# A change to a kernel

A Trainium2 kernel in raw Bass. Each change is traced through the code before it is run; then its result is given, and at the end why.

## The inputs

From the reference program:

~~~python
kernel_name = 'mk_decoder_preln_d1_seqx_r4_4d487b'
~~~

The reference program's inputs, by name, type and shape:

~~~text
x: float32 [8, 256, 256]
ctx_1024: float32 [8, 256, 256]
itok_SxS2_0_2016: int32 [256, 256]
L0_attn_Wq: float32 [256, 256]
L0_attn_Wk: float32 [256, 256]
L0_attn_Wv: float32 [256, 256]
L0_attn_Wo: float32 [256, 256]
L0_attn_gw: float32 [1, 16]
L0_attn_sw: float32 [1, 16]
L0_xattn_igate_w: float32 [8, 768]
L0_xattn_igate_b: float32 [8]
L0_xattn_fgate_w: float32 [8, 768]
L0_xattn_fgate_b: float32 [8]
L0_xattn_rpe: float32 [2017, 256]
L0_xattn_ln_w: float32 [256]
L0_xattn_ln_b: float32 [256]
L0_ffn_rn_g: float32 [256]
L0_ffn_rn_b: float32 [256]
L0_ffn_router_w: float32 [8, 256]
L0_ffn_router_b: float32 [8]
L0_ffn_ln_g: float32 [8, 256]
L0_ffn_ln_b: float32 [8, 256]
L0_ffn_w1: float32 [8, 256, 1024]
L0_ffn_b1: float32 [8, 1024]
L0_ffn_w2: float32 [8, 1024, 256]
L0_ffn_b2: float32 [8, 256]
~~~

## The kernel

This version passes the check below. Parts that the changes do not touch are left out, as marked.

~~~python
from contextlib import ExitStack
import numpy as np
import concourse.bass as bass
from concourse import mybir
from concourse.bass import ds
F32 = mybir.dt.float32
I32 = mybir.dt.int32
ALU = mybir.AluOpType
ACT = mybir.ActivationFunctionType
AX = mybir.AxisListType.X
P = 128
B, S, D = 8, 256, 256
T = B * S // P
HA, DA = 16, 16
HX, DX = 8, 32
E, I = 8, 1024
KC = D // P
HC = HA // KC
XC = HX // KC
LN_EPS = 1e-5
MLSTM_EPS = 1e-6
C_ID, C_TRI, C_TRIREV, C_ONE, C_BLK = 0, 128, 256, 384, 512
C_HM16, C_HM32, C_IOTA = 640, 648, 652
C_TOK, C_CNT, C_TILE, C_RESET, C_PAR, C_CENT, C_PAD, C_W = 660, 676, 692, 732, 860, 862, 990, 999
NT = 2 * B * S // P + E * (P - 1) // P
ROW = D + 1 + E
NBLK = 257
GRP = 8
NBUF = 86
NPT, LAG = 4, 3
GG = 2
LEAD = 6
# ... lines 33 to 40 stand in the diff
QL = 16
def constants():
    c = np.zeros((P, C_W), np.float32)
    p = np.arange(P)
    c[:, C_ID:C_ID + P] = np.eye(P)
    c[:, C_TRI:C_TRI + P] = p[:, None] <= p[None, :]
    c[:, C_TRIREV:C_TRIREV + P] = p[:, None] >= P - 1 - p[None, :]
    c[:, C_ONE:C_ONE + P] = 1.0
    c[:, C_BLK:C_BLK + P] = p[:, None] // DA == p[None, :] // DA
    c[:, C_HM16:C_HM16 + HC] = p[:, None] // DA == np.arange(HC)[None, :]
    c[:, C_HM32:C_HM32 + XC] = p[:, None] // DX == np.arange(XC)[None, :]
    c[:, C_IOTA:C_IOTA + E] = np.arange(E)[None, :] - E
    c[:, C_TOK:C_TOK + T] = p[:, None] + P * np.arange(T)[None, :]
    c[:, C_CNT:C_CNT + T] = P * np.arange(T)[None, :]
    c[:, C_TILE:C_TILE + NT] = np.arange(NT)[None, :]
    c[:, C_RESET:C_RESET + E * T] = np.arange(E * T)[None, :] % T != 0
    c[:, C_PAR:C_PAR + 2] = p[:, None] // DA % 2 == np.arange(2)[None, :]
    c[:, C_CENT:C_CENT + P] = DX ** 0.5 * (np.eye(P) - (p[:, None] // DX == p[None, :] // DX) / DX)
    c[:, C_PAD] = B * S + p
    return c
def hop_layout(hops):
    h = np.asarray(hops)
    idx = np.empty((P, NBLK), np.int32)
    idx[:, 0] = h[S - 1, S - 1:P - 1:-1]
    for n in range(1, P):
        idx[:n, n] = h[n - 1, :n]
        idx[n:, n] = h[S - 1 - n, S - 1 - np.arange(n, P)]
    idx[:, P] = h[P - 1, :P]
    idx[:, P + 1:] = h[P:, :P].T
    return idx
class Chain:
    def __init__(self, eng, sem, base=0):
        self.eng, self.sem, self.n, self.base = eng, sem, 0, base
    def __call__(self, ins):
        self.n += 1
        ins.then_inc(self.sem, 1)
        self.eng.wait_ge(self.sem, self.base + self.n)
def build(nc, x_d, ctx_d, ctxr_d, idx_d, cst_d, wqT_d, wkT_d, wvT_d, woT_d, wk_d, gw_d, sw_d, wg_d, gb_d,
          rpe_d, lnw_d, lnb_d, rng_d, rnb_d, rw_d, rb_d, lg_d, lb_d, w1_d, b1_d, w2_d, b2_d, out_d):
    ctx = ExitStack()
    with ctx:
        early, late = ExitStack(), ExitStack()
        done_with = []
        stage = [early]
        def sem(name):
            h = stage[0].enter_context(nc.semaphore(name))
            if stage[0] is early:
                done_with.append(h)
            return h
        def prime(sp, *groups):
            for g in groups:
                for h in g:
                    sp.sem_inc(h, 1)
        def retire(sp):
            for h in done_with:
                sp.sem_clear(h)
        def sems(name, n=2):
            return [sem(f"{name}{k}") for k in range(n)]
        def sb(name, shape, dt=F32):
            return ctx.enter_context(nc.sbuf_tensor(name, shape, dt))
        cst = sb("cst", [P, C_W])
        ident = cst[:, C_ID:C_ID + P]
        tri = cst[:, C_TRI:C_TRI + P]
        trirev = cst[:, C_TRIREV:C_TRIREV + P]
        ones = cst[:, C_ONE:C_ONE + P]
        blkm = cst[:, C_BLK:C_BLK + P]
        hm16 = cst[:, C_HM16:C_HM16 + HC]
        hm32 = cst[:, C_HM32:C_HM32 + XC]
        par = cst[:, C_PAR:C_PAR + 2]
        cent = cst[:, C_CENT:C_CENT + P]
        X = sb("X", [P, T, D])
        QT = sb("QT", [P, KC, B, S])
        G = sb("G", [P, NBUF * D])
        KH, RING = G[:, 0:64 * D], G[:, 64 * D:NBUF * D]
        E1 = sb("E1", [P, 1024])
        U = sb("U", [P, U_W])
        eps_ap = sb("eps", [P, 2])
        pad_v = sb("pad_v", [P, 8])
        PET = sb("PET", [P, NPT, 512])
        GT = sb("GT", [P, 2, 2, HX, B])
        hopi = sb("hopi", [P, NBLK], I32)
        EX = sb("EX", [P, 2, HX * B])
        AT = sb("AT", [P, 2, HX * B])
        pswide = ctx.enter_context(nc.psum_tensor("ps", [P, 8 * 512], F32))
        psum = [pswide[:, k * 512:(k + 1) * 512] for k in range(8)]
        slots = sb("slots", [P, 2 * T], I32)
        tile_e = sb("tile_e", [P, NT], I32)
        rows_dram = nc.dram_tensor("slot_rows", [NT * P, ROW], F32).ap()
        class Carve:
            def __init__(self, t, size):
                self.t, self.at, self.size = t, 0, size
            def __call__(self, *shape):
                n = int(np.prod(shape))
                a = self.t[:, self.at:self.at + n]
                self.at += n
                assert self.at <= self.size, (self.at, self.size)
                names = [f"d{k}" for k in range(len(shape))]
                if len(shape) == 1:
                    return a
                kw = {k: s for k, s in zip(names, shape)}
                return a.rearrange(f"p ({' '.join(names)}) -> p {' '.join(names)}", **kw)
        def bank(k, *shape):
            n = int(np.prod(shape))
            a = psum[k][:, 0:n]
            if len(shape) == 1:
                return a
            names = [f"d{j}" for j in range(len(shape))]
            return a.rearrange(f"p ({' '.join(names)}) -> p {' '.join(names)}", **dict(zip(names, shape)))
        def passes(eng, step):
            with eng.Fori(0, B // 2 - 1) as i:
                step(i, False)
            step(B // 2 - 1, True)
        cu = Carve(U, U_W)
        ce = Carve(PET[:, :, :].rearrange("p a b -> p (a b)"), NPT * 512)
        wqT, wkT, woT = cu(KC, D), cu(KC, D), cu(KC, D)
        wvx = cu(KC, D + 2 * HA)
        wg6 = cu(6, 2 * HX)
        gbias = cu(2 * HX)
        gwc, swc, swb = cu(1), cu(1), cu(HC)
        lnbb = cu(D)
        xna = [ce(2, D) for _ in range(2)]
        xnT = [cu(KC, S) for _ in range(2)]
        qm = cu(2, KC, S)
        ql = [cu(KC, P) for _ in range(2)]
        kT = cu(KC, S)
        ktok = cu(D)
        v2 = [[cu(HA, 2 * DA) for _ in range(2)] for _ in range(2)]
        vx = [cu(2, D + 2 * HA) for _ in range(2)]
        am = [cu(KC, 4, 2, P) for _ in range(2)]
        sm = cu(KC, P)
        gcT = cu(KC, S)
        lgx = cu(2, HA, DA)
        att = cu(KC, S)
        xn2 = cu(2, D)
        cx = cu(2, D)
        cxT = cu(KC, S)
        st = [cu(2, 6) for _ in range(2)]
        mv = [cu(2, 2) for _ in range(2)]
        rstd = [cu(2) for _ in range(2)]
        st2, mv2, rstd2 = cu(2, 6), cu(2, 2), cu(2)
        eg = [cu(2, 2 * HA) for _ in range(2)]
        lgg = [cu(2, HA) for _ in range(2)]
        gc = [cu(2, HA) for _ in range(2)]
        coef = [cu(2, HA) for _ in range(2)]
# ... lines 185 to 191 stand in the diff
        ch_v, ch_a = sem("ch_v"), sem("ch_a")
        mv_r, rstd_r, xn_r, mv2_r, rstd2_r, xn2_r = (
            sem("mv_r"), sem("rstd_r"), sem("xn_r"), sem("mv2_r"), sem("rstd2_r"), sem("xn2_r"))
        cx_ld, xt_full, xt_r, ct_full, ct_r, qt_full, qt_r = (
            sem("cx_ld"), sem("xt_full"), sem("xt_r"), sem("ct_full"), sem("ct_r"), sem("qt_full"), sem("qt_r"))
        v_full, v_r, q_full, q_r, k_full, k_r, kk_full, kk_r = (
            sem("v_full"), sem("v_r"), sem("q_full"), sem("q_r"), sem("k_full"), sem("k_r"), sem("kk_full"), sem("kk_r"))
        eg_r, g_r, lg_r, cum_full, cl_r, gc_r, vp_r = (
            sem("eg_r"), sem("g_r"), sem("lg_r"), sem("cum_full"), sem("cl_r"), sem("gc_r"), sem("vp_r"))
        s_full, am_r, av_d, st_full, sm_r = sem("s_full"), sem("am_r"), sem("av_d"), sem("st_full"), sem("sm_r")
        lgx_r, gf_full, gcl_r, gct_r, att_r = sem("lgx_r"), sem("gf_full"), sem("gcl_r"), sem("gct_r"), sem("att_r")
        out_full, x1_r, gate_full, gate_r = sem("out_full"), sem("x1_r"), sem("gate_full"), sem("gate_r")
        NU = 4
# ... lines 205 to 216 stand in the diff
        with nc.Block() as block:
            @block.sync
            def _(sp):
                sp.dma_start(hopi[:, :], idx_d).then_inc(ld_idx, 16)
                sp.dma_start(X[:, 0:4], x_d[0:2].rearrange("b (c p) d -> p (b c) d", p=P)).then_inc(ld_x, 16)
                sp.dma_start(cst[:, :], cst_d).then_inc(ld_cst, 16)
                sp.dma_start(gwc, gw_d).then_inc(ld_s, 16)
                sp.dma_start(swc, sw_d).then_inc(ld_s, 16)
                sp.dma_start(wg6, wg_d.rearrange("(k p) n -> p k n", p=P)).then_inc(ld_g, 16)
                sp.dma_start(gbias, gb_d.partition_broadcast(P)).then_inc(ld_g, 16)
                sp.dma_start(lnbb, lnb_d.partition_broadcast(P)).then_inc(ld_lnb, 16)
                sp.dma_start(X[:, 4:T], x_d[2:B].rearrange("b (c p) d -> p (b c) d", p=P)).then_inc(ld_xr, 16)
                for b in range(B):
# ... lines 230 to 241 stand in the diff
                    if issued[0] < NFIRST:
                        pool.wait_ge(signal, count)
                        gathers(1)
                gathers(10)
                pool.wait_ge(ld_lnb, 16)
                for b in range(-1, B + 1):
                    new, now, old = b + 1 < B, 0 <= b < B, b >= 1
                    if new:
                        gather_behind(xt_full, b + 2)
                    if now:
                        gather_behind(s_full, 2 * b + 1)
                    if new:
                        gather_behind(v_full, 2 * b + 3)
                    if old:
                        gather_behind(out_full, b)
                    if new:
                        gather_behind(v_full, 2 * b + 4)
                    if now:
                        gather_behind(s_full, 2 * b + 2)
                        gather_behind(av_d, NU * b + 2)
                    if new:
                        gather_behind(q_full, b + 2)
                        gather_behind(k_full, b + 2)
# ... lines 265 to 271 stand in the diff
                    if new:
                        gather_behind(cum_full, b + 2)
                gathers(NFIRST)
            @block.tensor
            def _(pe):
                pe.wait_ge(ld_cst, 16)
                def fold_weights():
                    pe.wait_ge(ld_wk, 16)
                    pe.wait_ge(w_ready, 1)
                    for k in range(KC):
                        for o in range(KC):
                            mm = pe.matmul(bank(0, 512)[:, k * HA + o * HC:k * HA + (o + 1) * HC],
                                           wkN[:, o, k * P:(k + 1) * P], swb, start=True, stop=True)
                    mm.then_inc(w_full, 1)
                    pe.wait_ge(w_ready, 2)
                    pe.wait_ge(ld_w, 16 * 4)
                def turn(dst, src, done):
                    for k in range(KC):
                        for c in range(2):
                            mm = pe.transpose(dst[:, k, c * P:(c + 1) * P], src[:, c, k * P:(k + 1) * P], ident)
                    mm.then_inc(done, 1)
                def tokens_turned(b):
                    pe.wait_ge(xn_r, b + 1)
                    if b >= 3:
                        pe.wait_ge(gate_r, b - 2)
                    turn(bank(5, KC, S), xna[b % 2], xt_full)
                def context_turned(b):
                    pe.wait_ge(cx_ld, 16 * (b + 1))
                    pe.wait_ge(cl_r, min(b + 2, B))
                    turn(bank(7, KC, S), cx, ct_full)
                def queries_turned(b):
                    pe.wait_ge(xn2_r, b + 1)
                    pe.wait_ge(x1_r, b + 1)
                    turn(bank(6, KC, S), xn2, qt_full)
                def value(b, c):
                    if c == 0:
                        pe.wait_ge(xt_r, b + 1)
                    else:
                        pe.wait_ge(v_r, 2 * b + 1)
                    o = bank(5, 512)[:, 0:D + 2 * HA]
                    for k in range(KC):
                        mm = pe.matmul(o, xnT[b % 2][:, k, c * P:(c + 1) * P], wvx[:, k, :],
                                       start=(k == 0), stop=(k == KC - 1))
                    mm.then_inc(v_full, 1)
                def feature(b, o, w, done):
                    for j in range(KC):
                        for k in range(KC):
                            mm = pe.matmul(o[:, j, :], w[:, k, j * P:(j + 1) * P], xnT[b % 2][:, k, :],
                                           start=(k == 0), stop=(k == KC - 1))
                    mm.then_inc(done, 1)
                def query(b):
                    pe.wait_ge(v_r, 2 * b + 2)
                    feature(b, bank(5, KC, S), wqT, q_full)
                def key(b):
                    pe.wait_ge(xt_r, b + 1)
                    if b >= 1:
                        pe.wait_ge(sm_r, b)
                    feature(b, bank(7, KC, S), wkT, k_full)
                def key_tokens(b):
                    pe.wait_ge(k_r, b + 1)
                    for j in range(KC):
                        mm = pe.transpose(bank(7, KC, P)[:, j, :], kT[:, j, 0:P], ident)
                    mm.then_inc(kk_full, 1)
                def cum(b):
                    pe.wait_ge(lg_r, b + 1)
                    pe.wait_ge(kk_r, b + 1)
                    o = bank(7, 2, HA)
                    pe.matmul(o[:, 0, :], tri, lgg[b % 2][:, 0, :], start=True, stop=True)
                    pe.matmul(o[:, 1, :], ones, lgg[b % 2][:, 0, :], start=True, stop=False)
                    pe.matmul(o[:, 1, :], tri, lgg[b % 2][:, 1, :], start=False, stop=True).then_inc(cum_full, 1)
                def score(b, c):
                    if c == 0:
                        pe.wait_ge(q_r, b + 1)
                        pe.wait_ge(k_r, b + 1)
                    if b + c >= 1:
                        pe.wait_ge(am_r, NU * b + 2 * c)
                    for j in range(KC):
                        for g in range(4):
                            r = slice(32 * g, 32 * g + 32)
                            mm = pe.matmul(bank(g, KC, 2, P)[:, j], kT[r, j, c * P:(c + 1) * P],
# ... lines 352 to 452 left out
            def _(act):
# ... lines 454 to 485 left out
                for b in range(-1, B + 1):
# ... lines 487 to 493 left out
                    if now:
# ... lines 495 to 497 left out
                        nc.scalar.activation(lgx, lgg[b % 2].unsqueeze(3).to_broadcast([P, 2, HA, DA]), ACT.Copy) \
# ... lines 499 to 527 left out
            def _(dve):
# ... lines 529 to 536 left out
                def stats(b, st, mv, done):
                    spacer()
                    for c in range(2):
                        ins = nc.vector.bn_stats(st[:, c, :], X[:, 2 * b + c, :])
# ... lines 541 to 545 left out
                def norm(b, dst, mv, rstd, ready, done):
                    dve.wait_ge(ready, b + 1)
                    for c in range(2):
                        ins = nc.vector.tensor_scalar(dst[:, c, :], X[:, 2 * b + c, :], mv[:, c, 0:1], rstd[:, c:c + 1],
                                                      ALU.subtract, ALU.mult)
                    ins.then_inc(done, 1)
                def attended(b):
# ... lines 553 to 556 left out
                    nc.vector.scalar_tensor_tensor(att, gcT, 1e-6, bank(4, KC, S), ALU.add, ALU.mult) \
                        .then_inc(att_r, 1)
                def masked(b, n):
# ... lines 560 to 564 left out
                    nc.vector.tensor_tensor(am[c][:, j], s, tri.unsqueeze(1).unsqueeze(1).to_broadcast([P, 4, 2, P]),
                                            ALU.mult).then_inc(am_r, 1)
                def residual(b):
                    dve.wait_ge(out_full, b + 1)
                    xt = X[:, 2 * b:2 * b + 2, :]
                    nc.vector.tensor_tensor(xt, bank(6, 2, D), xt, ALU.add).then_inc(x1_r, 1)
                    dve.wait_ge(x1_r, b + 1)
                    stats(b, st2, mv2, mv2_r)
                def sigmoids(b):
                    u = b % 2
                    dve.wait_ge(eg_r, b + 1)
                    link(nc.vector.tensor_scalar(eg[u], eg[u], 1.0, None, ALU.add))
                    link(nc.vector.reciprocal(eg[u], eg[u]))
                    nc.vector.tensor_scalar(coef[u], eg[u][:, :, 0:HA], 1e-6, None, ALU.max).then_inc(g_r, 1)
                def gated_values(b):
# ... lines 580 to 583 left out
                    link(nc.vector.tensor_scalar(gc[u], gc[u], 1e-6, None, ALU.add))
                    link(nc.vector.reciprocal(eg[u][:, :, 0:HA], gc[u]))
                    link(nc.vector.tensor_tensor(coef[u], coef[u], eg[u][:, :, 0:HA], ALU.mult))
                    for c in range(2):
                        ins = nc.vector.tensor_tensor(packed(v2[u][c]),
                                                      vx[u][:, c, 0:D].rearrange("p (a s e) -> p a s e", s=2, e=DA),
                                                      coef[u][:, c, :].rearrange("p (a s) -> p a s", s=2).unsqueeze(3)
                                                      .to_broadcast([P, HA // 2, 2, DA]), ALU.mult)
                    ins.then_inc(vp_r, 1)
                def state(b):
                    dve.wait_ge(st_full, b + 1)
                    nc.vector.tensor_tensor(sm, bank(7, KC, P), blkm.unsqueeze(1).to_broadcast([P, KC, P]), ALU.mult) \
                        .then_inc(sm_r, 1)
                def gates(b):
                    dve.wait_ge(gate_full, b + 1)
                    for c in range(2):
                        o = GT[:, c, :, :, b:b + 1].rearrange("p g h o -> p (g h) o")
                        ins = nc.vector.tensor_tensor(o, bank(5, 2, 2 * HX)[:, c, :].unsqueeze(2), gbias.unsqueeze(2), ALU.add)
# ... lines 602 to 622 left out
                nc.vector.tensor_tensor(wg6[:, 2:4, :], wg6[:, 2:4, :], wg6[:, 4:6, :], ALU.add).then_inc(w_ready, 1)
# ... lines 624 to 649 left out
                        norm(b + 2, xna[b % 2], mv[b % 2], rstd[b % 2], rstd_r, xn_r)
                    if now:
                        clamp(gcT, bank(6, KC, S), gf_full, b + 1, gcl_r)
                    if new:
                        clamp(gc[(b + 1) % 2], bank(7, 2, HA), cum_full, b + 2, cl_r)
        KHf = U[:, 0:KH_W].rearrange("p (a h b n) -> p a h b n", a=2, h=HX, b=B)
        KHx = U[:, 0:KH_W].rearrange("p (a x n) -> p a x n", a=2, n=PITCH)
        QA = U[:, KH_W // 2:KH_W // 2 + 2 * QP * 128].rearrange("p (k n j t h b) -> p k n j t h b", k=2, n=QP, j=KC, t=2, h=XC)
        QB = [a.rearrange("p (n j h b) -> p n j h b", n=QL, j=KC, h=XC) for a in (E1[:, :], U[:, KH_W:KH_W + 1024])]
        R = HX * B
        r_t, r_l, r_F, r_a = [E1[0:R, k * S:(k + 1) * S] for k in range(4)]
        r_ml, r_M = U[0:R, KH_W:KH_W + S], U[0:R, KH_W + S:KH_W + 2 * S + P]
        r_rev, r_one = U[0:R, KH_W + 2 * S + P:KH_W + 2 * S + 2 * P], ones[0:R, 0:1].to_broadcast([R, S])
        m_dram = nc.dram_tensor("run_max", [R, S + P], F32).ap()
        q_v, q_a, side_cp, filled = sem("q_v"), sem("q_a"), sem("side_cp"), sem("filled")
        turned, prod = sem("turned"), sem("prod")
        pet_r, kh_cp = sems("pet_r"), sems("kh_cp")
        r_full, r_ch, r_ab, r_ln, r_am = sem("r_full"), sem("r_ch"), sem("r_ab"), sem("r_ln"), sem("r_am")
        ex_r, r_M_r, r_tt, r_dma, r_ach = sem("ex_r"), sem("r_M_r"), sem("r_tt"), sem("r_dma"), sem("r_ach")
        NPAIR = (NBLK + 1) // 2
        NGRP = (NBLK + GRP - 1) // GRP
        NPA, NPB = P // QP, (NBLK - P + QL - 1) // QL
        Q_CHAIN, Q_TURN, Q_FOUR = 4, 14, 24
        def tiles(q):
            return range(2 * q, min(2 * q + 2, NBLK))
        def gathered(n):
            g = n // GG
            return sum(16 * (min(NBLK, (k + 1) * GG) - k * GG) for k in range(g % NGS, g + 1, NGS))
        def turn_bank(q):
            return q % 3 if q < Q_FOUR else q % 4
        def turn_copy(copy, wait, q):
            wait(turned, q + 1)
            if q >= NPT:
                wait(prod, q - NPT + 1)
            w = len(tiles(q)) * KC * P
            copy(PET[:, q % NPT, 0:w], bank(turn_bank(q), 512)[:, 0:w]).then_inc(pet_r[q % 2], 1)
        def mixed(g):
            o = 512 * (4 + 2 * (g % 2))
            return pswide[:, o:o + 1024].rearrange("p (j t x n) -> p j t x n", j=KC, t=2, n=GRP)
        def mixed_out(g):
            return KHx[:, 0, :, g * GRP:(g + 1) * GRP].rearrange("p (j x) n -> p j x n", j=KC)
        def single(g):
            return bank(4 + 2 * (g % 2), HX * B, GRP)
        def piece_start(k):
            return k * QP if k < NPA else P + (k - NPA) * QL
        def piece_of(n):
            return n // QP if n < P else NPA + (n - P) // QL
        def query_sides(k, j):
            n0 = piece_start(k)
            if k >= NPA:
                n1 = min(n0 + QL, NBLK)
                return [(QB[(k - NPA) % 2][:, 0:n1 - n0, j], QT[:, j, :, n0 - 1:n1 - 1].rearrange("p b s -> p s b"))]
            out = QA[:, k % 2, :, j]
            low = QT[:, j, :, n0 - 1:n0 + QP - 1] if n0 else QT[:, j, :, 0:QP - 1]
            high = QT[:, j, :, S - 1 - n0:S - 1 - n0 - QP:-1]
            sides = [(out[:, 0 if n0 else 1:QP, 0], low.rearrange("p b s -> p s b")),
                     (out[:, :, 1], high.rearrange("p b s -> p s b"))]
            if n0 == 0:
                sides.append((out[:, 0:1, 0], QT[:, j, :, S - 1:S].rearrange("p b s -> p s b")))
            return sides
        def query_free(wait, k):
            if 2 <= k < NPA or k >= NPA + 2:
                wait(prod, piece_start(k - 1) // 2)
            if k == NPA:
                wait(r_dma, 16)
                wait(r_tt, 2)
        def piece_at(q):
            for k in range(2, NPA):
                if q == piece_start(k - 1) // 2 + LAG:
                    return [k]
            if q == piece_start(NPA) // 2 - 8:
                return [NPA, NPA + 1]
            for k in range(NPA + 2, NPA + NPB):
                if q == piece_start(k - 1) // 2 + LAG:
                    return [k]
            return []
        with nc.Block() as block:
            @block.sync
            def _(sp):
                sp.dma_start(rows_dram.rearrange("(n p) d -> p n d", p=P),
# ... lines 730 to 741 stand in the diff
                def turn(q):
                    n0 = 2 * q
                    pe.wait_ge(gat[n0 // GG % NGS], gathered(n0))
                    last = [p for p in range(q) if turn_bank(p) == turn_bank(q)]
                    if last:
                        pe.wait_ge(pet_r[last[-1] % 2], last[-1] // 2 + 1)
                    elif turn_bank(q) == 3:
                        pe.wait_ge(ex_r, 1)
                    o = bank(turn_bank(q), 2, KC, P)
                    for n in tiles(q):
                        src = rows_of(n)
                        for j in range(KC):
                            mm = pe.transpose(o[:, n % 2, j, :], src[:, j * P:(j + 1) * P], ident)
                    mm.then_inc(turned, 1)
                def products(q):
                    pe.wait_ge(pet_r[q % 2], q // 2 + 1)
                    g = 2 * q // GRP
                    if 2 * q % GRP == 0 and g >= 2:
                        pe.wait_ge(kh_cp[g % 2], g // 2)
                    pet = PET[:, q % NPT, :].rearrange("p (n j m) -> p n j m", n=2, j=KC)
                    for n in tiles(q):
                        k = piece_of(n)
                        if n == piece_start(k):
                            pe.wait_ge(q_v, k + 1)
                            pe.wait_ge(q_a, k + 1)
                        for j in range(KC):
                            if n >= P:
                                r = min(4, GRP - n % GRP)
                                o = single(g)[:, j * XC * B:(j + 1) * XC * B, n % GRP:n % GRP + r].rearrange("p x n -> p n x")
                                rhs = QB[(k - NPA) % 2][:, n - piece_start(k), j].rearrange("p h b -> p (h b)") \
                                    .unsqueeze(1).to_broadcast([P, r, XC * B])
                            else:
                                r = min(2, GRP - n % GRP)
                                o = mixed(g)[:, j, :, :, n % GRP:n % GRP + r].rearrange("p t x n -> p n t x")
                                rhs = QA[:, k % 2, n % QP, j].rearrange("p t h b -> p t (h b)").unsqueeze(1) \
                                    .to_broadcast([P, r, 2, XC * B])
                            mm = pe.matmul(o, pet[:, n % 2, j, :], rhs, start=True, stop=True, skip_group_check=True)
                    mm.then_inc(prod, 1)
                for g in range(2):
                    for c in range(2):
                        mm = pe.transpose(bank(3, 2, 2, P)[0:R, g, c, :], GT[:, c, g].rearrange("p h b -> p (h b)"), ident)
                mm.then_inc(r_full, 1)
                for q in range(NPAIR + LAG):
                    if q < NPAIR:
                        turn(q)
                    if q >= LAG:
                        products(q - LAG)
                    if q == Q_TURN:
                        pe.wait_ge(r_am, 1)
                        o = bank(3, 4, R)
                        pe.transpose(o[:, 0], r_a[:, 0:P], ident[0:R, 0:R])
                        pe.transpose(o[:, 1], r_rev, ident[0:R, 0:R]).then_inc(r_tt, 1)
                        pe.transpose(o[:, 2], r_ml[:, 0:P], ident[0:R, 0:R])
                        pe.transpose(o[:, 3], r_ml[:, P:S], ident[0:R, 0:R]).then_inc(r_tt, 1)
            @block.scalar
            def _(act):
                def query_piece(k):
                    query_free(act.wait_ge, k)
                    for out, src in query_sides(k, 1):
                        for h in range(XC):
                            ins = nc.scalar.activation(out[:, :, h], src, ACT.Copy, scale=hm32[:, h:h + 1])
                    ins.then_inc(q_a, 1)
                def copy(out, src):
                    return nc.scalar.activation(out, src, ACT.Copy)
                query_piece(0)
                act.wait_ge(r_full, 1)
                act.wait_ge(turned, NSPARE // 2)
                nc.scalar.activation(r_t, bank(3, 2, S)[0:R, 1, :], ACT.Abs).then_inc(r_ab, 1)
                act.wait_ge(r_ab, 1)
                nc.scalar.activation(r_l, r_t, ACT.Exp, scale=-1.0).then_inc(r_ach, 1)
                act.wait_ge(r_ach, 1)
                nc.scalar.activation(r_l, r_l, ACT.Ln, bias=ones[0:R, 0:1]).then_inc(r_ln, 1)
                query_piece(1)
                for q in range(NPAIR + LAG + 2):
                    if q < NPAIR and q % 2 == 0:
                        turn_copy(copy, act.wait_ge, q)
                    for k in piece_at(q):
                        query_piece(k)
                    if q == Q_TURN + 2:
                        act.wait_ge(r_tt, 2)
# ... lines 822 to 824 left out
                    if q >= 4 + LAG and (q - LAG) % 4 == 0 and g < NGRP:
                        act.wait_ge(prod, min((g + 1) * GRP, NBLK + 1) // 2)
                        if g < NMIX:
                            copy(mixed_out(g), mixed(g)[:, :, 1]).then_inc(side_cp, 1)
                        elif g % 2 == 0:
                            if g == NMIX:
                                copy(KHx[:, 0, :, P:P + 1], single(g)[:, :, 0:1])
                            w = min(GRP, NBLK - g * GRP)
                            copy(KHx[:, 1, :, g * GRP - P:g * GRP - P + w], single(g)[:, :, 0:w]).then_inc(kh_cp[g % 2], 1)
            @block.vector
            def _(dve):
                def query_piece(k):
                    query_free(dve.wait_ge, k)
                    for out, src in query_sides(k, 0):
                        n = out.shape[1]
                        ins = nc.vector.tensor_tensor(out, src.unsqueeze(2).to_broadcast([P, n, XC, B]),
                                                      hm32.unsqueeze(1).unsqueeze(3).to_broadcast([P, n, XC, B]), ALU.mult)
                    ins.then_inc(q_v, 1)
                def select(g):
                    dve.wait_ge(side_cp, g + 1)
                    for j in range(KC):
                        w = 1 if g == 0 else 0
                        n0 = g * GRP + w
                        ins = nc.vector.copy_predicated(mixed_out(g)[:, j, :, w:GRP],
                                                        tri.bitcast(I32)[:, n0 - 1:(g + 1) * GRP - 1].unsqueeze(1)
                                                        .to_broadcast([P, XC * B, GRP - w]),
# ... lines 851 to 856 left out
                for q in range(NPAIR + LAG + 2):
                    if q < NPAIR and q % 2 == 1:
# ... lines 859 to 861 left out
                    if q == Q_CHAIN:
# ... lines 863 to 865 left out
                        link(nc.vector.tensor_tensor_scan(r_F, r_one, r_t, 0.0, ALU.mult, ALU.add))
# ... lines 867 to 870 left out
                        nc.vector.tensor_tensor(r_ml, r_F, r_M[:, 0:S], ALU.add)
                        nc.vector.tensor_copy(r_rev, r_a[:, S - 1:P - 1:-1]).then_inc(r_am, 1)
                    g = (q - 4 - LAG) // 4
                    if q >= 4 + LAG and (q - LAG) % 4 == 0 and g < NGRP:
                        if g < NMIX:
                            select(g)
                        elif g % 2 == 1:
                            dve.wait_ge(prod, min((g + 1) * GRP, NBLK + 1) // 2)
# ... lines 879 to 885 left out
        co = Carve(G, NBUF * D)
# ... lines 887 to 896 left out
        m_ld, w_one, v1_one = sem("m_ld"), sem("m_w_one"), sem("m_v1_one")
        mx_ld, keys_full, mk_r, cent_full, v1_r = sems("m_mx_ld"), sem("m_keys_full"), sem("m_mk_r"), sem("m_cent_full"), sem("m_v1_r")
        nm_ld, far_add, D_r = sems("m_nm_ld", ND), sem("m_far_add"), sem("m_D_r")
        s_full, add_r, c_r, pv_full = sem("m_s_full"), sem("m_add_r"), sem("m_c_r"), sem("m_pv_full")
        hs_r, sq_r, var_r, inv_r, hn_r, w_r, x2_r = (
            sem("m_hs_r"), sem("m_sq_r"), sem("m_var_r"), sem("m_inv_r"), sem("m_hn_r"), sem("m_w_r"), sem("m_x2_r"))
        m_ch, m_ach, w_ch = sem("m_ch"), sem("m_ach"), sem("m_w_ch")
        NUNIT = KC * B
        with nc.Block() as block:
# ... lines 906 to 932 left out
            def _(pool):
# ... lines 934 to 939 left out
                def residual(b):
                    pool.wait_ge(hn_r, b + 1)
                    h = hn[b % 2].rearrange("p c h d -> p c (h d)")
                    nc.gpsimd.tensor_tensor(h, h, lnwb.unsqueeze(1).to_broadcast([P, 2, D]), ALU.mult).then_inc(w_r, 1)
                    pool.wait_ge(w_r, b + 1)
                    xt = X[:, 2 * b:2 * b + 2, :]
                    nc.gpsimd.tensor_tensor(xt, xt, h, ALU.add).then_inc(x2_r, 1)
# ... lines 947 to 953 left out
                nc.gpsimd.tensor_scalar(lnwb, lnwb, 1.0, None, ALU.add).then_inc(w_one, 1)
# ... lines 955 to 962 left out
            def _(pe):
# ... lines 964 to 993 left out
                def values(u):
# ... lines 995 to 1000 left out
                    for hh in range(XC):
                        h = j * XC + hh
                        v = [v1[b % 2][:, c, h, :].unsqueeze(1).to_broadcast([P, NREP, NVX]) for c in range(2)]
# ... lines 1004 to 1078 left out
            def _(dve):
                link = Chain(dve, m_ch)
                def add(u):
# ... lines 1082 to 1087 left out
                    nc.vector.tensor_tensor(tt[u % 2][:, :, 0:S].rearrange("p h (a s) -> p h a s", a=2),
                                            s[:, :, 0:S].rearrange("p h (a s) -> p h a s", a=2),
                                            KHf[:, :, hs4, b, 1:PITCH].rearrange("p a h s -> p h a s"), ALU.add)
                    nc.vector.tensor_tensor(tt[u % 2][:, :, S:S + P], s[:, :, S:S + P], KHf[:, 0, hs4, b, P - 1::-1], ALU.add) \
# ... lines 1092 to 1096 left out
                def spread(b):
# ... lines 1098 to 1101 left out
                    link(nc.vector.scalar_tensor_tensor(nrm[u], nrm[u], MLSTM_EPS, exv, ALU.add, ALU.max))
                    link(nc.vector.scalar_tensor_tensor(nrm[u], nrm[u], LN_EPS, nrm[u], ALU.mult, ALU.mult))
                    dve.wait_ge(sq_r, b + 1)
                    link(nc.vector.tensor_reduce(out=var[u].rearrange("p c h -> p (c h)"),
                                                 in_=sq.rearrange("p c h d -> p (c h) d"), op=ALU.add, axis=AX))
                    nc.vector.scalar_tensor_tensor(var[u], var[u], 1.0 / DX, nrm[u], ALU.mult, ALU.add).then_inc(var_r, 1)
                def scale(b):
# ... lines 1109 to 1112 left out
                    nc.vector.tensor_tensor(hn[u], hs[u][:, :, :, 0:DX], inv[u].unsqueeze(3).to_broadcast([P, 2, HX, DX]),
                                            ALU.mult).then_inc(hn_r, 1)
                link(nc.vector.tensor_scalar(EX[:, :, :], EX[:, :, :], MLSTM_EPS, None, ALU.add))
                for u in range(NUNIT):
                    add(u)
# ... lines 1118 to 1150 left out
        f_ld, f_w, f_rb = sem("f_ld"), sem("f_w"), sem("f_rb")
# ... lines 1152 to 1154 left out
        f_ch, f_ach, f_df, f_ex, f_cb = sem("f_ch"), sem("f_ach"), sem("f_df"), sem("f_ex"), sem("f_cb")
        f_ct, f_cc, f_bb, f_pk, f_ps, f_sl = sem("f_ct"), sem("f_cc"), sem("f_bb"), sem("f_pk"), sem("f_ps"), sem("f_sl")
        f_wt, f_sc, f_x, f_st = sem("f_wt"), sem("f_sc"), sem("f_x"), sem("f_st")
# ... lines 1158 to 1167 left out
        Z_full, h_r, w1_v, w1_a, U_full, gel_r, Y_full, y_r, put = counters = [
            sem(n) for n in ("Z_full", "h_r", "w1_v", "w1_a", "U_full", "gel_r", "Y_full", "y_r", "put")]
        z_ld, meta_ld, scat = sems("z_ld"), sems("meta_ld"), sem("scat")
# ... lines 1171 to 1184 left out
        with nc.Block() as block:
            @block.sync
            def _(sp):
# ... lines 1188 to 1196 left out
                sp.dma_start(out_d[0:B * S].rearrange("(t p) d -> p t d", p=P), X[:, :, :]).then_inc(f_st, 16)
                sp.dma_start(out_d[B * S:B * S + P], X[:, 0]).then_inc(f_st, 16)
# ... lines 1199 to 1266 left out
            def _(dve):
# ... lines 1268 to 1277 left out
                nc.vector.tensor_tensor(rbb, bank(7, E), rbb, ALU.add)
                FCHAIN = FS
                with dve.Fori(0, B // FS) as i:
                    link = Chain(dve, f_ch, FCHAIN * i)
                    def tokens(u, c):
                        return X[:, ds(2 * FS * i + 2 * u + c, 1)].rearrange("p o d -> p (o d)")
# ... lines 1284 to 1300 left out
                    for u in range(FS):
                        dve.wait_ge(FL_full[u], i + 1)
                        nc.vector.tensor_tensor(LG[:, ds(2 * FS * i + 2 * u, 2), :], bank(4 + u, 2, E),
                                                rbb.unsqueeze(1).to_broadcast([P, 2, E]), ALU.add).then_inc(FL_cp[u], 1)
# ... lines 1305 to 1308 left out
                iota = cst[:, C_IOTA:C_IOTA + E].unsqueeze(1).to_broadcast([P, T, E])
                def wide(a):
                    return a.unsqueeze(2).to_broadcast([P, T, E])
                src = LG
                for k, m in enumerate((M1, M2)):
# ... lines 1314 to 1318 left out
                    if k == 0:
                        link(nc.vector.tensor_scalar(LG2, OH[0], -3.0e38, None, ALU.mult))
                        link(nc.vector.tensor_tensor(LG2, LG2, LG, ALU.add))
                        src = LG2
                nc.vector.tensor_tensor(picked, OH[0], OH[1], ALU.add).then_inc(f_pk, 1)
# ... lines 1324 to 1326 left out
                link(nc.vector.tensor_tensor_scan(upto.rearrange("p e t -> p (e t)"), cst[:, C_RESET:C_RESET + E * T],
                                                  count.rearrange("p e t -> p (e t)"), 0.0, ALU.mult, ALU.add))
                link(nc.vector.tensor_tensor(over, upto[:, :, T - 1:T].to_broadcast([P, E, T]),
                                             cst[:, C_CNT:C_CNT + T].unsqueeze(1).to_broadcast([P, E, T]), ALU.is_gt))
                link(nc.vector.tensor_reduce(out=ntile, in_=over, op=ALU.add, axis=AX))
                link(nc.vector.tensor_tensor_scan(tile_end, ones[:, 0:E], ntile, 0.0, ALU.mult, ALU.add))
                link(nc.vector.tensor_tensor(open_, tile_end.unsqueeze(1).to_broadcast([P, NT, E]),
                                             cst[:, C_TILE:C_TILE + NT].unsqueeze(2).to_broadcast([P, NT, E]), ALU.is_le))
                link(nc.vector.tensor_reduce(out=tile_f, in_=open_, op=ALU.add, axis=AX))
                nc.vector.tensor_scalar(tile_e[:, :], tile_f, float(E - 1), None, ALU.min)
                link(nc.vector.tensor_tensor(base, tile_end, ntile, ALU.subtract))
                link(nc.vector.tensor_scalar(base, base, float(P), -1.0, ALU.mult, ALU.add))
                link(nc.vector.tensor_tensor(upto, upto, count, ALU.subtract))
                link(nc.vector.tensor_tensor(slot_of, upto.rearrange("p e t -> p t e"),
                                             base.unsqueeze(1).to_broadcast([P, T, E]), ALU.add))
                link(nc.vector.tensor_tensor(slot_of, bank(0, T, E), slot_of, ALU.add))
                for k in range(2):
                    link(nc.vector.tensor_tensor(EQ, OH[k], slot_of, ALU.mult))
                    link(nc.vector.tensor_reduce(out=slot_f[:, k * T:(k + 1) * T], in_=EQ, op=ALU.add, axis=AX))
                nc.vector.tensor_copy(slots[:, :], slot_f).then_inc(f_sl, 1)
                dve.wait_ge(f_ex, 1)
                link(nc.vector.tensor_scalar(PR, M2, 1.0, None, ALU.add))
# ... lines 1349 to 1352 left out
                nc.vector.tensor_tensor(comb, OH[0], OH[1], ALU.add).then_inc(f_cb, 1)
                dve.wait_ge(f_bb, 1)
                for t in range(0, T, 2):
                    ins = nc.vector.tensor_tensor(X[:, t:t + 2, :], bank(t // 2, 2, D), X[:, t:t + 2, :], ALU.add)
# ... lines 1357 to 1377 left out
            def _(pool):
                def step(n, u, i):
                    pool.wait_ge(y_r, done(n))
                    nc.gpsimd.tensor_tensor(pool_pad[:, 2 * u:2 * u + 1], ones[:, 0:1], ones[:, 1:2], ALU.mult)
                    pool.indirect_dma_start(out=out_d, out_offset=bass.IndirectOffsetOnAxis(ap=tok[:, u:u + 1], axis=0),
                                            in_=ysb[u], in_offset=None, bounds_check=B * S + P - 1, oob_is_err=True,
                                            compute_op=ALU.add).then_inc(scat, 16)
# ... lines 1385 to 1450 left out
            def _(dve):
# ... lines 1452 to 1459 left out
                def hidden(n, u, i):
# ... lines 1461 to 1463 left out
                    for k in range(KC):
                        ins = nc.vector.tensor_scalar(hT[u][:, k, :], bank(0, 2, KC, P)[:, u, k],
                                                      lgs[:, one(e), k], lbs[:, one(e), k], ALU.mult, ALU.add)
# ... lines 1467 to 1472 left out
                def step(n, u, i):
# ... lines 1474 to 1479 left out
                    nc.vector.tensor_scalar(tok[:, u:u + 1], meta[u][:, 0:1], 0.0, None, ALU.add)
# ... lines 1481 to 1484 left out
def kernel(**inputs):
# ... lines 1486 to 1506 left out
    args = [nc.dram_tensor(k, a.shape, mybir.dt.from_np(a.dtype), kind="ExternalInput").ap() for k, a in arrays.items()]
    out = nc.dram_tensor("out", (B * S + P, D), F32, kind="ExternalOutput").ap()
    build(nc, *args, out)
    return run_bass_kernel_spmd(nc, [arrays], core_ids=[0]).results[0]["out"][0:B * S].reshape(B, S, D)
~~~

## The check

Each version is built for the chip and then run in the instruction-level simulator with its race detector on. The run must end, and the outputs must be finite and agree with the reference within bounds. A version can fail by a data race, a semaphore race, a deadlock, NaN or inf, wrong values, a read of memory that it has not written, or a refusal by the build. The simulator fills memory that was never written with NaN and refuses most reads of bytes that still belong to an earlier tile.

## Change 1, to the kernel above

~~~diff
--- before.py
+++ after.py
@@ -33,8 +33,10 @@
 NMIX = P // GRP
 U_W = 17536
 NSPARE = 4
-NFIRST = NBUF + NSPARE
-NGS = NFIRST // GG
+NKEPT = 14
+NFULL = NBUF + NSPARE
+NFIRST = NFULL + NKEPT
+NGS = NFIRST // GG // 2
 PITCH = P + 1
 KH_W = 2 * HX * B * PITCH
 QP = 32
@@ -185,7 +187,8 @@
         wkN = am[0].rearrange("p a b c d -> p (a b c d)")[:, 0:KC * D].rearrange("p (k n) -> p k n", k=KC)
         sp_on = ctx.enter_context(nc.semaphore("sp_on"))
         gat = [ctx.enter_context(nc.semaphore(f"gathered{k}")) for k in range(NGS)]
-        ld_lnb = sem("ld_lnb")
+        ld_lnb, x_fin, x_ld, x_st = sem("ld_lnb"), sem("x_fin"), sem("x_ld"), sem("x_st")
+        kept_dram = nc.dram_tensor("tokens_kept", [NKEPT * P, D], F32).ap().rearrange("(t p) d -> p t d", p=P)
         ld_idx, ld_cst, ld_x, ld_xr, ld_w = sem("ld_idx"), sem("ld_cst"), sem("ld_x"), sem("ld_xr"), sem("ld_w")
         ld_wk, ld_s, ld_g = sem("ld_wk"), sem("ld_s"), sem("ld_g")
         w_ready, w_full = sem("w_ready"), sem("w_full")
@@ -205,12 +208,18 @@
         def rows_of(n):
             if n < NSPARE:
                 return E1[:, n * D:(n + 1) * D]
-            k = (n - NSPARE) % NBUF
+            if NFULL <= n < NFIRST:
+                return X[:, n - NFULL, :]
+            k = n - NSPARE if n < NFULL else (n - NFIRST) % NBUF
             return G[:, k * D:(k + 1) * D]
+        def last_in(n):
+            return n - NFIRST + NSPARE if n < NFIRST + NBUF else n - NBUF
         def packed(v):
             return v.rearrange("p (a s) e -> p a (s e)", s=2).rearrange("p a (s e) -> p a s e", e=DA)[:, :, 0:4:3, :]
         def gather(pool, n):
             dst = rows_of(n)
+            if n % GG == 0 and n >= NGS * GG:
+                pool.wait_ge(gat[n // GG % NGS], 16 * GG * (n // GG // NGS))
             pool.indirect_dma_start(out=dst, out_offset=None, in_=rpe_d,
                                     in_offset=bass.IndirectOffsetOnAxis(ap=hopi[:, n:n + 1], axis=0)) \
                 .then_inc(gat[n // GG % NGS], 16)
@@ -230,12 +239,19 @@
                     if b >= 1:
                         sp.wait_ge(ct_full, b)
                     sp.dma_start(cx, ctx_d[b].rearrange("(c p) d -> p c d", p=P)).then_inc(cx_ld, 16)
+                    if b >= 1:
+                        sp.wait_ge(x_fin, b)
+                        if b >= 2:
+                            sp.wait_ge(x_st, 16 * (b - 1))
+                        sp.dma_start(kept_dram[:, 2 * b - 2:2 * b], X[:, 2 * b - 2:2 * b, :]).then_inc(x_st, 16)
             @block.gpsimd
             def _(pool):
                 pool.wait_ge(ld_idx, 16)
                 issued = [0]
                 def gathers(n):
                     for k in range(issued[0], min(issued[0] + n, NFIRST)):
+                        if k >= NFULL:
+                            pool.wait_ge(x_st, 16 * ((k - NFULL) // 2 + 1))
                         gather(pool, k)
                     issued[0] = min(issued[0] + n, NFIRST)
                 def gather_behind(signal, count):
@@ -265,7 +281,7 @@
                     if old:
                         pool.wait_ge(xn2_r, b)
                         xt = X[:, 2 * b - 2:2 * b, :]
-                        nc.gpsimd.tensor_tensor(xt, xt, lnbb.unsqueeze(1).to_broadcast([P, 2, D]), ALU.add)
+                        nc.gpsimd.tensor_tensor(xt, xt, lnbb.unsqueeze(1).to_broadcast([P, 2, D]), ALU.add).then_inc(x_fin, 1)
                     if now:
                         gather_behind(av_d, NU * b + 4)
                         gather_behind(gf_full, b + 1)
@@ -730,12 +746,16 @@
                              cst[:, C_W - ROW:C_W].unsqueeze(1).to_broadcast([P, NT, ROW])).then_inc(filled, 16)
                 sp.wait_ge(r_M_r, 2)
                 sp.dma_start(m_dram, r_M).then_inc(r_dma, 16)
+                sp.wait_ge(turned, (NFIRST - 1) // 2 + 1)
+                sp.dma_start(X[:, 0:NKEPT, :], kept_dram).then_inc(x_ld, 16)
                 sp.wait_ge(filled, 16)
                 sp.wait_ge(r_dma, 16)
+                sp.wait_ge(x_ld, 16)
             @block.gpsimd
             def _(pool):
                 for n in range(NFIRST, NBLK):
-                    pool.wait_ge(turned, max((n - NBUF) // 2 + 1, min((n - NFIRST) * 3 // 4 + 1, n // 2 - LEAD)))
+                    evenly = (n - NFIRST) * (NPAIR - LEAD) // (NBLK - NFIRST) + 1
+                    pool.wait_ge(turned, max(last_in(n) // 2 + 1, min(evenly, n // 2 - LEAD)))
                     gather(pool, n)
             @block.tensor
             def _(pe):
~~~

### Trace

1. The hunks, in order.
 - Constants: `NKEPT = 14`, `NFULL = 90`, `NFIRST` goes from 90 to 104, and `NGS` from 45 to 104 // 2 // 2 = 26.
 - Semaphores: `x_fin`, `x_ld`, `x_st` are added, as is the DRAM tensor `tokens_kept`, viewed as [128, 14, 256].
 - `rows_of`: tiles 90 to 103 go to `X[:, 0..13]`, and later tiles go to ring slot `(n - 104) % 86`. `last_in` is new. `gather` gains a wait on its own `gat` semaphore.
 - Sync, first block: seven stores of `X` pairs to `kept_dram`, each gated by `x_fin`.
 - GpSimd, first block: gathers with k >= 90 wait on `x_st`, and the add of `lnbb` increments `x_fin`.
 - Second block: Sync reloads `X[:, 0:14]`, and GpSimd paces tiles 104 to 256 by `last_in` and `evenly`.

2. Shared `gat` semaphores. Tile pair g increments `gat[g % 26]` by 32 in total. Could a wait for an early pair be met by a later pair's partial counts? `pool.wait_ge(gat[n // GG % NGS], 16 * GG * (n // GG // NGS))` precedes the first tile of each reuse. For n = 52, g = 26, semaphore 0, the wait is 32. For n = 104, g = 52, semaphore 0, it is 64. For n = 256, g = 128, semaphore 24, it is 128. The Trainium skill's page on DMA bandwidth and descriptors warns that two DMAs sharing a semaphore can fill each other's count. Here a new pair starts only after the full count of the previous pair. The two tiles inside a pair are only awaited together: `gathered(n)` gives 32 for n = 0, 64 for n = 52, and 4 * 32 + 16 = 144 for n = 256. The explicit wait closes this.

3. Ring reuse. For n = 104, `rows_of` gives slot 0, which tile 4 held (4 - NSPARE = 0); `last_in(104)` = 104 - 104 + 4 = 4. For n = 189 the slot is 85, held by tile 89, and `last_in` is 89. For n = 190 the slot is 0 again, held by tile 104, and `last_in` is 104. The wait `last_in(n) // 2 + 1` counts the turn that read that tile. For n = 256, `last_in` is 170, giving 86; `evenly` is 152 * 123 // 153 + 1 = 123 and n // 2 - 6 is 122, so the wait is `turned >= 122`. Turns 0 to 121 need tiles up to 243 only, which are all issued earlier. No cycle arises here.

4. The stores. The Sync loop is `for b in range(B)`, so b = 1..7 store `X[:, 0:2]`, ..., `X[:, 12:14]`. Store b waits `x_fin >= b` and, from b = 2, `x_st >= 16 * (b - 1)`. The stores are serialised, and `x_st` ends at 112. Shapes agree: [128, 2, 256] on both sides. Gather k overwrites `X[:, k - 90]` after `x_st >= 16 * ((k - 90) // 2 + 1)`: k = 90 waits for 16, k = 96 for 64, k = 103 for 112. Each wait names the store of its own pair, so no read is overtaken by a gather.

5. Where in GpSimd's program do those waits fall? The queue runs its waits in program order, and `x_fin` is itself incremented on that queue, so the positions matter. `gather_behind` issues one gather while `issued[0] < NFIRST`, a bound that is now 104. Calls per trip: when `new`, six (`xt_full`, `v_full` twice, `q_full`, `k_full`, `cum_full`); when `now`, five (`s_full` twice, `av_d` twice, `gf_full`); when `old`, one (`out_full`).
 - `gathers(10)`: issued is 10.
 - b = -1: `new` only, issued is 16.
 - b = 0: `new` and `now`, 11 calls, issued is 27.
 - b = 1 to 5: 12 calls each, issued is 87.

6. Trip b = 6 in order: `xt_full` gives k = 87, `s_full` 88, `v_full` 89, `out_full` 90 (waits `x_st` 16), `v_full` 91 (16), `s_full` 92 (32), `av_d` 93 (32), `q_full` 94 (48), `k_full` 95 (48). Earlier adds at b = 1..5 have brought `x_fin` to 5, so the stores behind 16, 32 and 48 may run. Then the add for b = 6 brings `x_fin` to 6. After it come `av_d` 96 (64), `gf_full` 97 (64) and `cum_full` 98 (80). All of these depend on stores 1 to 5. Is Sync held back before those stores? Its other wait is `ct_full`, and store b waits on the add of the same trip. The GpSimd waits printed before that add concern batches already in flight. No earlier cycle shows in the printed lines; the middle of the PE loop is left out.

7. Trip b = 7: `new` is false (8 < 8 fails), `now` and `old` hold. In order:
 - `gather_behind(s_full, 15)`: k = 99, waits `x_st` 80. Store 5 gives it.
 - `gather_behind(out_full, 7)`: k = 100, waits 16 * (10 // 2 + 1) = 96. Store 6 needs `x_fin` 6, which the add of trip 6 has given.
 - `gather_behind(s_full, 16)`: k = 101, waits 96 too.
 - `gather_behind(av_d, 30)`: k = 102, waits 16 * (12 // 2 + 1) = 112.
 The value 112 needs the seventh store, which sits behind `sp.wait_ge(x_fin, b)` with b = 7. The seventh increment of `x_fin` belongs to `nc.gpsimd.tensor_tensor(xt, xt, lnbb..., ALU.add).then_inc(x_fin, 1)` in the `if old:` branch of this same trip 7, placed after the `av_d` call. GpSimd is therefore at a wait that stands before the instruction which would release it.

8. Could anything else release it? `x_st` is incremented only by the seven stores, and `x_fin` only by the add. `prime` can add ones to semaphores, but its calls are in lines left out and the diff adds no group with `x_fin`. The count was checked against contiguous lines: the printed loop meets the diff's lines 265 to 271 without a gap. Without `x_fin` 7, Sync stops at store 7 and GpSimd at k = 102; neither wait depends on timing.

9. Remaining places. The reload of `X[:, 0:14]` waits `turned >= 103 // 2 + 1 = 52`, so turns 0 to 51 have read tiles 0 to 103. `x_ld` is awaited before the block ends. Every byte of `kept_dram` that is reloaded is written by one of the seven stores. These places hold, but the second block is never reached.

10. Weighing. The ring slots, the shared counts and the reload all close. The one fault is a certain cycle in the first block: GpSimd waits for `x_st` 112 before gather 102, Sync waits for `x_fin` 7 before the store that brings 112, and the increment to 7 lies later on GpSimd's own queue. The forecast is a deadlock on every schedule.

Verdict before the run: it deadlocks (chance of passing: 3 in 100).

### Result

The version deadlocked.

~~~text
DeadlockException: Deadlock detected!
simulate(): machine quiescent with 5 timeline(s) still parked — deadlock:
  Core 0: PL waits for SP, SP waits for PL.
  The program has branches, so an instruction said to be still to come may never run.
  Core 0: PL is stuck at I-549 (EventSemaphore, just before kernel.py:223): x_st (Sem130) is 96 and must be >= 112. SP I-95 (DMACopy, kernel.py:246) would add 16, but comes 1 instruction after I-94, where SP is stuck.
  Core 0: SP is stuck at I-94 (EventSemaphore, just before kernel.py:246): x_fin (Sem128) is 6 and must be >= 7. PL I-554 (TensorTensor, kernel.py:284) would add 1, but comes 3 instructions after I-549, where PL is stuck; 1 more instruction would add to it.
  Core 0: ACT is stuck at I-2515 (EventSemaphore, just before kernel.py:822): barrier_Pool_Activation_PE_DVE_SP_release (Sem97) is 0 and must be >= 1. PL I-2524 (EventSemaphore) would add 4, but comes 11 instructions after I-549, where PL is stuck; 3 more instructions would add to it.
  Core 0: PE is stuck at I-2517 (EventSemaphore, just before kernel.py:802): barrier_Pool_Activation_PE_DVE_SP_release (Sem97) is 0 and must be >= 1. PL I-2524 (EventSemaphore) would add 4, but comes 11 instructions after I-549, where PL is stuck; 3 more instructions would add to it.
  Core 0: DVE is stuck at I-2519 (EventSemaphore, just before kernel.py:860): barrier_Pool_Activation_PE_DVE_SP_release (Sem97) is 0 and must be >= 1. PL I-2524 (EventSemaphore) would add 4, but comes 11 instructions after I-549, where PL is stuck; 3 more instructions would add to it.
~~~

## Trying a fix

Step 7 already found this cycle. PL waits at I-549 with x_st 96 against 112; SP waits at I-94 with x_fin 6 against 7. The releasing add, I-554, follows on PL. Gather 102 must fall behind that add, which one gather fewer in `gathers(10)` achieves.

~~~diff
--- before.py
+++ after.py
@@ -259,5 +259,5 @@
                         pool.wait_ge(signal, count)
                         gathers(1)
-                gathers(10)
+                gathers(9)
                 pool.wait_ge(ld_lnb, 16)
                 for b in range(-1, B + 1):
~~~

Trip 7 now starts with 98 gathers issued. Its four calls before the add take k = 98 to 101 and need at most x_st 96, which x_fin 6 permits. Gathers 102 and 103 follow the seventh add, so store 7 can supply 112. Buffers and totals stay unchanged. The remaining risk is a fault in the second block, never simulated to its end, or a left-out clearing of the new semaphores; the printed counts and slots there close. Chance of passing: 87 in 100.

The patched version passed the check.

The run confirms that the order with `gathers(9)` ends cleanly, second block included; the patched version was not run on a chip. The patch cures the fault, since k = 102 now falls on the first call after the seventh add. It gives up one early gather and moves the later ones back by one call. The margin is nil: one more gather issued before that add would bring the cycle back.

## Why change 1 failed

The rule that decides the case comes from the code and the message: a wait must not precede, on its own queue, the instruction that ultimately releases it. Before the change `NFIRST` was 90, so no gather in the first block waited for a store, and none wrote into `X`. The Trainium skill's page on debugging hangs lists unsatisfiable waits as a cause, so a chip would hang too (not run).

The trace in hindsight. Step 7 decided it, on the counts of steps 5 and 6, and step 8 closed the cycle. Step 6 left the middle of the PE loop unseen, and step 8 left the `prime` calls unseen; the message settles both: `x_st` at 96 shows that six stores were done, and `x_fin` at 6 shows that nothing besides the six adds had raised it. Step 2 has one slip that changes nothing: its 32 per pair is 16 for pair 128, which holds tile 256 alone, as its own 144 shows. The closings of ring reuse, shared counts and reload in steps 2, 3 and 9 were not reached to their end by the failing run; the patched version ran through them and passed.

To carry over. When a change makes an engine wait for a DMA that itself waits on that engine's own work, count the calls of every loop trip, the last included, and check that each such wait comes after the instruction on its own queue that ultimately releases it.
